# A change to a kernel

A Trainium2 kernel in raw Bass. Each change is traced through the code before it is run; then its result is given, and at the end why.

## The inputs

From the reference program:

~~~python
kernel_name = 'mk_cond_resid_d2_seqx_r4_99b236'
~~~

The reference program's inputs, by name, type and shape:

~~~text
x: float32 [32, 64, 1024]
itok_B_2_6: int32 [32]
condB_codebook: float32 [32]
L0_cond_W_gate: float32 [2752, 1024]
L0_cond_W_up: float32 [2752, 1024]
L0_cond_W_down: float32 [1024, 2752]
L0_cond_A_gate: float32 [1, 16, 16, 1024]
L0_cond_B_gate: float32 [1, 16, 2752, 16]
L0_cond_A_up: float32 [1, 16, 16, 1024]
L0_cond_B_up: float32 [1, 16, 2752, 16]
L0_cond_A_down: float32 [1, 16, 16, 2752]
L0_cond_B_down: float32 [1, 16, 1024, 16]
L1_cond_weight: float32 [1024, 1024]
L1_cond_scale_log: float32 [1024, 8, 1]
L1_cond_lora_A: float32 [64, 1024]
L1_cond_lora_B: float32 [1024, 64]
~~~

## The kernel

This version passes the check below. Parts that the changes do not touch are left out, as marked.

~~~python
import concourse.bass as bass
from concourse import mybir
from contextlib import ExitStack
F32 = mybir.dt.float32
F32R = mybir.dt.float32r
I32 = mybir.dt.int32
U8 = mybir.dt.uint8
ALU = mybir.AluOpType
ACT = mybir.ActivationFunctionType
AX = mybir.AxisListType
P = 128
BATCH, SEQ, H = 32, 64, 1024
F = 2752
RANK, NADAPT = 16, 16
LRANK = 64
NCODE = 32
TG = 512
NG = BATCH * SEQ // TG
BG = TG // SEQ
NPAIR = BG // 2
NB = 3
KT = H // P
NT = F // P
FREST = F - NT * P
FT = NT + 1
FC = 3
HT = H // P
HALF_TG = TG // 2
WARM = 11
EARLY = 6
UNIT = KT * P
# ... lines 32 to 37 stand in the diff
SLOTS = 4
LN_B = FT + HT
PIECES = [(256 * i, 256) for i in range(5)] + [(1280, 384), (1664, 384)]
QCOLS = sum(w for _, w in PIECES)
QW = max(w for _, w in PIECES)
NQ = len(PIECES) * NG
assert QCOLS * NG == KT * H and U_FFN % SLOTS == 0
NPIECE = len(PIECES)
BUFFERS = 2
MID = NCODE // 2
QSTEPS = 5 + 2 * (NCODE - 1) + 4
EXP_STEPS = 27
SETUP_STEPS = 4 + 10 + 2 * 5 + 1
HALF = float(0.5)
LOG2E = 1.4426950408889634
LN2_HI, LN2_LO = 0.693359375, -2.12194440e-4
EXP_POLY = [1.9875691500e-4, 1.3981999507e-3, 8.3334519073e-3, 4.1665795894e-2, 1.6666665459e-1,
            5.0000001201e-1]
ROUND = 12582912.0
def build(nc, x_in, idx_in, code_in, w_in, agu_in, bgu_in, ad_in, bd_in, qw_in, slog_in, qa_in, qb_in,
          mask_gu_in, out):
    ctx = ExitStack()
    with ctx:
        def sb(name, shape, dt=F32):
            return ctx.enter_context(nc.sbuf_tensor(name, shape, dt))
        def sem(name):
            return ctx.enter_context(nc.semaphore(name))
        def dram(name, shape):
            return nc.dram_tensor(name, shape, F32, kind="Internal").ap()
        agu_g = dram("agu_gathered", [NG, 2, P, 2, 4, KT * RANK])
# ... lines 68 to 77 left out
        w_hi = sb("w_hi", [P, SLOTS, UNIT], F32R)
        w_lo = sb("w_lo", [P, SLOTS, UNIT], F32R)
        w_raw = sb("w_raw", [P, 2, UNIT])
# ... lines 81 to 105 left out
        idx_f = x1[0:1, 0, TG - 2 * BATCH:TG].rearrange("p (a n) -> p a n", a=2)
        idx = sb("idx", [1, BATCH], I32)
        def f32(ap):
            return ap.bitcast(F32)
        w_first = gated[:, :, :].rearrange("p a n -> p (a n)")
        b_second = x_raw.rearrange("p a (b n) -> p (a b) n", n=2 * P)[:, 0:NB, :]
        HALVES = (slice(0, UNIT // 2), slice(UNIT // 2, UNIT))
        FIRST_PARTS = (slice(0, 1), slice(1, 2), slice(2, 4), slice(4, 6), slice(6, KT))
        e_all = x1[:, :, :].rearrange("p a n -> p (a n)").rearrange("p (b n) -> p b n", n=KT * H // P)
        e_scale, e_recip, sn, sr, sp_, s1, s2 = (e_all[:, i, :] for i in range(7))
        sx = e_scale
        def bank(name):
            return ctx.enter_context(nc.psum_tensor(name, [P, TG], F32))
        gate_ps = [bank("gate_ps0"), bank("gate_ps1")]
        up_ps = [bank("up_ps0"), bank("up_ps1")]
        t_wide = ctx.enter_context(nc.psum_tensor("t_wide", [P, 2 * TG], F32))
        t_ps = t_wide[:, 0:TG]
        out_ps = [t_wide[:, TG:2 * TG], bank("out_ps1")]
        td_ps = [t_ps, gate_ps[0]]
        code_ps = bank("code_ps")[:, 0:NCODE]
        idx_loaded, code_loaded, masks_loaded = sem("idx_loaded"), sem("code_loaded"), sem("masks_loaded")
        slog_loaded, scale_stored = sem("slog_loaded"), sem("scale_stored")
        a_gathered, b_gathered, d_gathered = sem("a_gathered"), sem("b_gathered"), sem("d_gathered")
        w_loaded = [sem("w_loaded0"), sem("w_loaded1")]
        x_loaded = [sem("x_loaded0"), sem("x_loaded1")]
        b_first_loaded = sem("b_first_loaded")
        w_first_loaded, a_first_rounded = sem("w_first_loaded"), sem("a_first_rounded")
        half_rounded, half_split = sem("half_rounded"), sem("half_split")
        zero_made, table_loaded, t_zeroed = sem("zero_made"), sem("table_loaded"), sem("t_zeroed")
        b_early_gathered, b_rest_gathered = sem("b_early_gathered"), sem("b_rest_gathered")
# ... lines 136 to 141 stand in the diff
        q_ab_rounded, q_ab_split = sem("q_ab_rounded"), sem("q_ab_split")
        x_first_loaded = [sem(f"x_first_loaded{i}") for i in range(len(FIRST_PARTS))]
        x1_loaded = sem("x1_loaded")
        exp_step = sem("exp_step")
        w_rounded, w_split = sem("w_rounded"), sem("w_split")
        x_rounded, x_split = sem("x_rounded"), sem("x_split")
        b_rounded, b_split = sem("b_rounded"), sem("b_split")
        silu_done, act_rounded = sem("silu_done"), sem("act_rounded")
        prod_done, act_split, evac_done = sem("prod_done"), sem("act_split"), sem("evac_done")
        t_masked_s, t_rounded_s, t_rest_s = sem("t_masked_s"), sem("t_rounded_s"), sem("t_rest_s")
        t_summed, t_lower = sem("t_summed"), sem("t_lower")
        t_hi_placed, t_lo_placed = sem("t_hi_placed"), sem("t_lo_placed")
        xsum_done = sem("xsum_done")
        x1_stored, x1_free = sem("x1_stored"), sem("x1_free")
        out_stored = [sem("out_stored0"), sem("out_stored1")]
        out_rest_stored = sem("out_rest_stored")
        unit_done, x_used, delta_done = sem("unit_done"), sem("x_used"), sem("delta_done")
        lora_done = sem("lora_done")
        q_step, weff_stored, piece_stored = sem("q_step"), sem("weff_stored"), sem("piece_stored")
        setup_step, idx_ready, scale_ready = sem("setup_step"), sem("idx_ready"), sem("scale_ready")
        def by_tile(w, slot):
            return w[:, slot, :].rearrange("p (k c) -> p k c", k=KT)
        def is_ad(at):
            return U_AD <= at < U_D
        NARROW = P // 2
        R0, R1, R2, R3 = (slice(32 * j, 32 * j + 32) for j in range(4))
        LEFT, RIGHT = slice(0, P), slice(P, 2 * P)
        B_LO_ROWS, B_LO_OF = slice(P // 2, P), slice(0, NB, 2)
        def lo_hi_place(t, pair):
            return t[R2 if pair % 2 == 0 else R3, 2 * (pair // 2), LEFT if pair % 2 == 0 else RIGHT]
# ... lines 172 to 175 left out
        def a_parts(c):
            for h, w in enumerate((w_hi, w_lo)):
                tiles = by_tile(w, c % SLOTS)
                hi, lo = tiles[:, :, 0:NARROW], tiles[:, :, NARROW:P]
                if is_ad(c):
                    raw = w_raw[:, c % 2, :].rearrange("p (h b k c) -> p h k b c", h=2, k=KT, c=RANK)[:, h, :, :, :]
                    yield hi.rearrange("p k (b c) -> p k b c", c=RANK), lo.rearrange("p k (b c) -> p k b c", c=RANK), raw
                else:
                    raw = w_raw[:, c % 2, :].rearrange("p (m h e k c) -> p h m k e c", m=2, h=2, k=KT, c=RANK)
                    for m in range(2):
                        rows = slice(2 * RANK * m, 2 * RANK * m + 2 * RANK)
                        yield (hi[:, :, rows].rearrange("p k (e c) -> p k e c", c=RANK),
                               lo[:, :, rows].rearrange("p k (e c) -> p k e c", c=RANK), raw[:, h, m, :, :, :])
        t_rest, t_lower_rows = gated[0:NARROW, 0, :], gated[0:NARROW, 1, :]
        def by_pair(t, s):
            return t[:, s * HALF_TG:(s + 1) * HALF_TG].rearrange("r (s n) -> r s n", s=2)
        def by_token(t, s, m):
            return t[0:NARROW, s * HALF_TG:(s + 1) * HALF_TG].rearrange("r (s m n) -> r s m n", s=2, n=SEQ)[:, :, m, :]
        def wide(row, s):
            return t_wide[row:row + NARROW, s * TG:(s + 1) * TG].rearrange("r (s w n) -> r s w n", s=2, w=2)
        def raw_by_tile(c, last):
            return w_raw[:, c % 2, :].rearrange("p (k c) -> p k c", k=KT)
        def loop(engine, end):
            return nc.Fori(0, end, engines=[engine.engine], hint_back_edge=True)
        block = ctx.enter_context(nc.Block())
        @block.sync
        def _(sp):
            def wait(semaphore, value):
                sp.wait_ge(semaphore, value)
                sp.nop(nofuse=True)
            def load_unit(c, half, src):
# ... lines 207 to 212 stand in the diff
                return ad_g[bass.ds(g, 1), s, :, :, :].rearrange("a p b n -> (a p) (b n)")
            def w_eff(o):
                return weff_d[:, :, o * P:(o + 1) * P]
            def load_x(m, j, src):
                wait(x_split, m - 1)
                sp.dma_start(x_raw[:, j % 2, :], src[:, j, :]).then_inc(x_loaded[j % 2], 16)
            def by_row(src, pairs):
                return src[:, :, pairs, :, :].rearrange("a t c r n -> r (a t c) n")
            def load_b(n, src, width):
                wait(b_split, n + 1)
                sp.dma_start(b_raw[R2, :, 0:width], by_row(src, slice(0, 3))).then_inc(b_loaded, 16)
                sp.dma_start(b_raw[R3, :, 0:width], by_row(src, slice(1, 4))).then_inc(b_loaded, 16)
                sp.dma_start(b_raw[R0, B_LO_OF, 0:width], by_row(src, slice(0, 4, 3))).then_inc(b_loaded, 16)
                sp.dma_start(b_raw[R1, B_LO_OF, 0:width], by_row(src, slice(0, 4, 3))).then_inc(b_loaded, 16)
                sp.dma_start(b_raw[0:64, 1, 0:width],
                             src[:, :, 1:3, :, :].rearrange("a t c r n -> (a t c r) n")).then_inc(b_loaded, 16)
            def adapter(g, b):
                return bass.ds(sp.value_load(idx[0:1, bass.ds(g * BG + b, 1)], min_val=0, max_val=NADAPT - 1), 1)
            def gather_a(g, s, b, one):
                sp.dma_start(agu_g[bass.ds(g, 1), bass.ds(s, 1), :, :, b, :].rearrange("a s p m n -> (a s p) m n"),
                             agu_in[one, :, :, :].rearrange("a p m n -> (a p) m n")).then_inc(a_gathered, 16)
            def gather_b(g, s, b, one, part=slice(0, FT), gathered=b_gathered):
                rows, pair = slice(b % 2 * RANK, b % 2 * RANK + RANK), bass.ds(s * 2 + b // 2, 1)
                sp.dma_start(bgu_g[bass.ds(g, 1), part, pair, rows, :].rearrange("a t c k n -> (a t) (c k) n"),
                             bgu_in[one, part, :, :].rearrange("a t k n -> (a t) k n")).then_inc(gathered, 16)
            def gather_d(g, s, b, one):
                rows, pair = slice(b % 2 * RANK, b % 2 * RANK + RANK), bass.ds(s * 2 + b // 2, 1)
                sp.dma_start(ad_g[bass.ds(g, 1), :, :, bass.ds(s * 4 + b, 1), :].rearrange("a t p b n -> (a t) p (b n)"),
                             ad_in[one, :, :, :].rearrange("a t p n -> (a t) p n")).then_inc(d_gathered, 16)
                sp.dma_start(bd_g[bass.ds(g, 1), :, pair, rows, :].rearrange("a t c k n -> (a t) (c k) n"),
                             bd_in[one, :, :, :].rearrange("a t k n -> (a t) k n")).then_inc(d_gathered, 16)
            sp.dma_start(idx_raw[:, :], idx_in).then_inc(idx_loaded, 16)
            for part, loaded in zip(FIRST_PARTS, x_first_loaded):
# ... lines 246 to 248 left out
                sp.dma_start(x_staged[:, part, :], x_in[0, :, part, :]).then_inc(loaded, 16)
            first += [adapter(0, b) for b in range(BG // 2, BG)]
            def load_a_first(s):
                c = U_A + s
                raw = w_raw[:, c % 2, :].rearrange("p (m b n) -> p m b n", m=2, b=BG // 2)
                wait(w_split, c - 1)
                for b in range(BG // 2):
                    sp.dma_start(raw[:, :, b, :],
                                 agu_in[first[s * (BG // 2) + b], :, :, :].rearrange("a p m n -> (a p) m n")).then_inc(w_loaded[c % 2], 16)
            load_a_first(0)
            load_a_first(1)
            def load_b_rows(raw, n, part, loaded):
                for b in part:
                    at = (R3 if b // 2 == 3 else R2).start + b % 2 * RANK
                    sp.dma_start(raw[at:at + RANK, min(b // 2, 2), :],
                                 bgu_in[first[b], n, :, :].rearrange("a r n -> (a r) n")).then_inc(loaded, 16)
            def copy_b(raw, copied):
                sp.dma_start(raw[R3, 0:2, :], raw[R2, 1:3, :]).then_inc(copied, 16)
                sp.dma_start(raw[R0, 0:2, :], raw[R2, 0:2, :]).then_inc(copied, 16)
                sp.dma_start(raw[R1, 0:2, :], raw[R2, 0:3:2, :]).then_inc(copied, 16)
            load_b_rows(b_raw, 0, range(BG), b_first_loaded)
            wait(x_split, 2)
            load_b_rows(b_second, 1, range(BG // 2), b_second_loaded)
            load_unit(5, 0, w_in[5 - U_P, :, :])
            wait(b_first_loaded, 16 * BG)
            copy_b(b_raw, b_loaded)
            load_b_rows(b_second, 1, range(BG // 2, BG), b_second_loaded)
            load_unit(6, 0, w_in[6 - U_P, :, :])
            wait(b_second_loaded, 16 * BG)
            copy_b(b_second, b_second_copied)
            for b in range(BG):
                if b == 1:
# ... lines 281 to 288 stand in the diff
                gather_b(0, b // 4, b % 4, first[b], slice(3, EARLY), b_early_gathered)
            def b_source(g, n):
                if n < FT:
                    return bgu_g[bass.ds(g, 1), n:n + 1, :, :, :]
                return bd_g[bass.ds(g, 1), n - FT:n - FT + 1, :, :, :]
            def ffn(g, last, first_group=False):
                half = g * (U_FFN // 2)
                def before(c):
                    if 41 <= c <= 5 + 2 * NT and c % 2 == 1:
                        q = (c - 5) // 2
                        load_b(g * LN_B + q, b_source(g, q), 2 * P)
                    if 52 <= c <= 73 and (c - 52) % 3 == 0:
                        n = FT + (c - 52) // 3
                        load_b(g * LN_B + n, b_source(g, n), P)
                    if 50 <= c <= 71 and (c - 50) % 3 == 0:
                        j = (c - 50) // 3
                        if last:
                            if j == 0:
                                wait(x1_stored, 16 * HT)
                            load_x((g + 1) * KT + j, j, x1_d[0, :, :, :])
                        else:
                            load_x((g + 1) * KT + j, j, x_in[bass.ds(g + 1, 1), :, :, :].rearrange("a p k n -> (a p) k n"))
                def unit(c):
# ... lines 312 to 317 stand in the diff
                        load_unit(c, half, w_in[c - U_P - FC, :, :])
                    elif last:
                        load_unit(c, half, w_eff(c - U_FFN))
                    elif c < U_FFN + U_A:
                        load_unit(c, half, w_in[c - U_FFN, :, :])
                    elif c < U_FFN + SLOTS:
                        load_unit(c, half, a_gu(g + 1, c - U_FFN - U_A))
                    else:
                        load_unit(c, half, w_in[c - U_FFN - U_P, :, :])
# ... lines 327 to 335 stand in the diff
                                wait(b_early_gathered, 16 * BG)
                            if first_group and i == 0 and k == 2 * (EARLY - 2):
                                wait(b_rest_gathered, 16 * BG)
                            load_b(g * LN_B + q,
                                   bgu_g[bass.ds(g, 1), bass.ds(q, 1), :, :, :], 2 * P)
                        if k % 4 == 1:
                            gather_d(g, i, k // 4, adapter(g, i * 4 + k // 4))
                        if k % 4 == 3 and not last:
                            one = adapter(g + 1, i * 4 + k // 4)
                            gather_a(g + 1, i, k // 4, one)
                            gather_b(g + 1, i, k // 4, one)
                        if first_group and i == 0 and k < BG:
                            gather_b(0, k // 4, k % 4, first[k], slice(EARLY, FT), b_rest_gathered)
                if first_group:
                    for i in range(2):
                        pairs(i)
                else:
                    with loop(sp, 2) as i:
                        pairs(i)
                wait(d_gathered, (g + 1) * (2 * 16 * BG))
                for c in range(40, U_FFN):
                    unit(c)
                if not last:
                    wait(a_gathered, (g + 1) * (16 * BG))
                for c in range(U_FFN, U_FFN + SLOTS):
                    if last:
                        wait_w_eff(c - U_FFN)
                    unit(c)
                if not last:
                    wait(b_gathered, (g + 1) * (16 * BG))
                    load_b((g + 1) * LN_B, b_source(g + 1, 0), 2 * P)
                    unit(U_FFN + 4)
                    unit(U_FFN + 5)
                    unit(U_FFN + 6)
                    load_b((g + 1) * LN_B + 1, b_source(g + 1, 1), 2 * P)
                    unit(U_FFN + 7)
# ... lines 372 to 374 left out
            def second(g, last):
                half = NG * (U_FFN // 2) + g * (HT // 2)
                def store(o, cols=slice(0, TG), extra=0, stored=None):
                    wait(evac_done, (NG + g) * HT + (o + 1 + BUFFERS + extra))
                    sp.dma_start(out[bass.ds(g, 1), o, :, cols].rearrange("a p n -> (a p) n"),
                                 x1[:, o % 2, cols]).then_inc(stored or out_stored[o % 2], 16)
                def load(c):
                    if c < HT:
                        wait_w_eff(c)
                    load_unit(c, half, w_eff(c % HT))
                load(SLOTS)
                load(SLOTS + 1)
# ... lines 387 to 390 left out
                for o in range(HT):
# ... lines 392 to 396 left out
                    c = SLOTS + 2 + o
                    if c < (HT if last else HT + SLOTS):
                        load(c)
                    if o < KT // 2 and not last:
                        part = slice(2 * o, 2 * o + 2)
                        sp.dma_start(x_staged[:, part, :],
                                     x1_d[bass.ds(g + 1, 1), :, part, :].rearrange("a p k n -> (a p) k n")).then_inc(x1_loaded, 16)
            ffn(0, False, True)
            with loop(sp, NG - 2) as g:
                ffn(g + 1, False)
            ffn(NG - 1, True)
            for credited in out_stored:
                sp.sem_inc(credited, 16)
            with loop(sp, NG - 1) as g:
# ... lines 411 to 416 left out
        def _(pool):
            def wait(semaphore, value):
                pool.wait_ge(semaphore, value)
                pool.nop(nofuse=True)
            def load_adapter(g, i, raw=q_b):
                at, width = PIECES[i]
                for rows in (slice(0, LRANK), slice(LRANK, 2 * LRANK)):
                    pool.dma_start(q_a[rows, :], qa_in[:, bass.ds(g * 8 + at // 256, 1), :].rearrange("r a n -> r (a n)")).then_inc(q_ab_loaded, 16)
# ... lines 425 to 482 left out
            def row(g, i, r):
                at, width = PIECES[i]
                return scale_row[r:r + 1, bass.ds(g * QCOLS + at, width)].to_broadcast([P, width])
            def load_piece(g, i):
                at, width = PIECES[i]
                pool.dma_start(q_w[:, 0:width], qw_in[:, bass.ds(g * QCOLS + at, width)]).then_inc(q_loaded, 16)
# ... lines 489 to 500 left out
                    wait(delta_done, n + 1)
                    load_adapter(*after)
                    wait(q_step, n * QSTEPS + (3 + QSTEPS))
                    load_piece(*after)
            def finish(g, last, i):
                n, (at, width) = g * NPIECE + i, PIECES[i]
                wait(q_step, n * QSTEPS + 2 * QSTEPS)
                if i + 1 < NPIECE:
                    load_scale(g, i + 1)
                elif not last:
                    load_scale(g + 1, 0)
                pool.dma_start(weff_flat[:, bass.ds(g * QCOLS + at, width)], q_out[:, 0:width]).then_inc(weff_stored, 16)
                wait(weff_stored, n * 16 + 16)
                pool.sem_inc(piece_stored, 1)
            def ffn(g, last):
                for i in range(5):
                    fetch_after(g, last, i)
                    finish(g, last, i)
                for i in range(5, NPIECE):
                    fetch_after(g, last, i)
                    for j in range((i - 5) * 4, (i - 5) * 4 + 4):
                        store_x1(g * HT + j, j, x1_d[bass.ds(g, 1), :, j, :].rearrange("a p n -> (a p) n"))
                    finish(g, last, i)
            wait(x_split, KT)
            load_piece(0, 0)
            load_scale(0, 0)
            with loop(pool, NG - 1) as g:
                ffn(g, False)
            ffn(NG - 1, True)
        @block.scalar
# ... lines 531 to 538 stand in the diff
                else:
                    done = copy(by_tile(w_hi, c % SLOTS), raw_by_tile(c, last))
                done.then_inc(w_rounded, 1)
            def round_x1(g, j):
                act.wait_ge(evac_done, (NG * HT + g * HT) + (j + 1 + BUFFERS))
                copy(x_hi[:, j, :], x_staged[:, j, :]).then_inc(x_rounded, 1)
            def round_b(n, width):
                act.wait_ge(b_loaded, 16 * (5 * n - 4))
                copy(b_stack[:, :, 0:width], b_raw[:, :, 0:width]).then_inc(b_rounded, 1)
            def round_ab(n, width, raw=q_b):
                act.wait_ge(q_ab_loaded, n * 64 + 64)
                copy(qa_stack[:, :], q_a[:, :]).then_inc(q_ab_rounded, 1)
                copy(qb_hi[:, 0:width], raw[:, 0:width]).then_inc(q_ab_rounded, 1)
            def lower_gu(g, s):
                act.wait_ge(unit_done, g * U_FFN + (U_A + s + 1))
                copy(by_pair(t_lower_rows, s), wide(NARROW, s)[:, :, 0, :]).then_inc(t_lower, 1)
            def round_gu(g, s):
                act.wait_ge(t_summed, 11 * g + 3 * s + 3)
                for m in range(2):
                    nc.scalar.activation(by_token(t_rounded, s, m), by_token(t_rest, s, m), ACT.Copy,
                                         scale=mask_gu[0:NARROW, BG // 2 + m:BG // 2 + m + 1]).then_inc(t_rounded_s, 1)
            def place_hi(g, s):
                act.wait_ge(t_rounded_s, 5 * g + 2 * s + 2)
                for m in range(2):
                    source = f32(by_pair(t_rounded[32 * m:32 * m + 32, :], s))
                    t = t_gu[:, m, :, :]
                    last = copy(t[R0, 0:2, LEFT] if s == 0 else t[R1, 1:3, RIGHT], source)
                    if s == 0 or m == 0:
                        for p in range(2):
                            last = copy(lo_hi_place(t, 2 * s + p), source[:, p, :])
                last.then_inc(t_hi_placed, 1)
            def place_d(g):
                for h in range(2):
                    copy(t_lower_rows[:, h * HALF_TG:(h + 1) * HALF_TG], td_ps[h][NARROW:P, 0:HALF_TG]).then_inc(t_lower, 1)
                act.wait_ge(t_masked_s, 3 * g + 3)
                copy(t_rounded[0:NARROW, :], t_masked[0:NARROW, :]).then_inc(t_rounded_s, 1)
                act.wait_ge(t_rounded_s, 5 * g + 5)
                halves = t_d[:, :, :].rearrange("r a n -> r (a n)").rearrange("r (a n) -> r a n", a=2)
                for p in range(2):
                    source = f32(t_rounded[32 * p:32 * p + 32, :].rearrange("r (s p n) -> r s p n", s=2, p=2)[:, :, p, :])
                    copy(t_d[(R2, R3)[p], B_LO_OF, (LEFT, RIGHT)[p]], source)
                    last = copy((halves[R1, :, 0:P], halves[R0, :, 2 * P:3 * P])[p], source)
                last.then_inc(t_hi_placed, 1)
            def silu_pair(q, k):
                act.wait_ge(act_split, q + 1)
                nc.scalar.activation(gated[:, k % 2, :], gate_ps[k % 2][:, :], ACT.Silu).then_inc(silu_done, 1)
            def round_act(q, k, dst):
                act.wait_ge(prod_done, q + 1 + BUFFERS)
                copy(dst, gated[:, k % 2:k % 2 + 1, :]).then_inc(act_rounded, 1)
            for c in (U_G0, U_UP0):
                act.dma_start(w_raw[:, c, :], w_in[c, :, :]).then_inc(w_loaded[c], 16)
            act.wait_ge(zero_made, 1)
            nc.scalar.activation(amax[:, :], amax[:, :], ACT.Silu).then_inc(table_loaded, 1)
            for part, loaded in zip(FIRST_PARTS, x_first_loaded):
                act.wait_ge(loaded, 16)
                for j in range(part.start, part.stop):
                    copy(x_hi[:, j, :], x_staged[:, j, :]).then_inc(x_rounded, 1)
                if part.start < 2:
                    act.wait_ge(w_loaded[part.start], 16)
                    for half in HALVES:
                        copy(w_hi[:, part.start, half], w_raw[:, part.start, half]).then_inc(half_rounded, 1)
                if part.start == 4:
                    act.dma_start(w_first, w_in[4 - U_P, :, :]).then_inc(w_first_loaded, 16)
            for c in (U_A, U_A + 1):
                act.wait_ge(w_loaded[c % 2], 16 * (1 + BG // 2))
                for hi, _, raw in a_parts(c):
                    copy(hi, raw).then_inc(a_first_rounded, 1)
# ... lines 606 to 612 stand in the diff
                if first:
                    act.wait_ge(w_first_loaded, 16)
                    copy(w_hi[:, 0, :], w_first).then_inc(w_rounded, 5)
                    act.wait_ge(w_split, 5)
                else:
                    round_unit(4, half)
                    round_b(g * LN_B, 2 * P)
                    done(U_UP0)
                    round_unit(5, half)
                lower_gu(g, 0)
                round_gu(g, 0)
                lower_gu(g, 1)
                if first:
                    act.wait_ge(t_zeroed, 1)
                place_hi(g, 0)
                round_gu(g, 1)
                if first:
                    act.wait_ge(b_loaded, 16 * 3)
                    act.wait_ge(b_first_last_copied, 16 * 2)
                    copy(b_stack[:, :, :], b_raw[:, :, :]).then_inc(b_rounded, 1)
                place_hi(g, 1)
                if first:
                    round_unit(5, half)
                round_unit(6, half)
                act.wait_ge(lora_done, g * FT + 1)
                if first:
                    act.wait_ge(b_second_copied, 16 * 3)
                    act.wait_ge(b_second_last_copied, 16 * 2)
                    copy(b_stack[:, :, :], b_second).then_inc(b_rounded, 1)
                else:
                    round_b(g * LN_B + 1, 2 * P)
                silu_pair(g * FT, 0)
# ... lines 645 to 651 stand in the diff
                    act.wait_ge(lora_done, g * FT + q + 1)
                def begin_piece(n, width):
                    act.wait_ge(setup_step, SETUP_STEPS)
                    act.wait_ge(delta_done, n + 1)
                    act.wait_ge(q_step, n * QSTEPS + QSTEPS)
# ... lines 657 to 662 stand in the diff
                        act.wait_ge(b_third_last_copied, 16 * 2)
                        round_b(2, 2 * P)
                        silu_pair(1, 1)
                    for k in range(8):
# ... lines 667 to 673 stand in the diff
                            q = i * 4 + (1 + k // 2)
                            if not ahead or k > 1:
                                paired(q)
# ... lines 677 to 683 stand in the diff
                            round_act(g * FT + q, 1 + k // 2, act_hi[:, bass.ds(q, 1), :])
                        if k == 4:
                            round_ab(g * NPIECE + i + 1, PIECES[at + 1][1])
                if first:
                    pairs(0, 0, (3,), True)
                    with loop(act, 3) as i:
                        pairs(i + 1, 0)
                else:
                    with loop(act, 4) as i:
                        pairs(i, 0)
                pairs(4, 4, (7,))
                done(44)
                round_unit(48, half)
                paired(NT)
                act.wait_ge(act_split, g * FT + NT + 1)
                nc.scalar.activation(gated[FREST:P, 1, :], gate_ps[1][0:FREST, :], ACT.Silu).then_inc(silu_done, 1)
                act.wait_ge(prod_done, g * FT + FT + BUFFERS)
                copy(act_hi[0:FREST, NT, :], gated[0:FREST, 1, :]).then_inc(act_rounded, 1)
                for v in (45, 46):
                    done(v)
                    round_unit(v + 4, half)
                done(47)
# ... lines 706 to 712 stand in the diff
                            j = it * 4 + k // 3
                            act.wait_ge(x_loaded[(k // 3) % 2], 16 * (g * 4 + it * 2 + (k // 3 // 2 + 1)))
                            act.wait_ge(xsum_done, g * HT + (j + 1))
                            copy(x_hi[:, slice(j, j + 1), :], x_raw[:, (k // 3) % 2:(k // 3) % 2 + 1, :]).then_inc(x_rounded, 1)
                        act.wait_ge(unit_done, base + it * 12 + (U_D + 1 + k))
                        if k % 3 == 0:
                            round_b(g * LN_B + it * 4 + (FT + k // 3), P)
                        round_unit(52 + it * 12 + k, half, last)
# ... lines 721 to 727 stand in the diff
                        for k in range(KT - 1):
                            act.wait_ge(x_used, g * (KT - 1) + (k + 1))
                            round_x1(g, k)
                    act.wait_ge(unit_done, base + (v + 1))
                    if v == HT - 1 and not last:
                        round_x1(g, v)
                    if v < HT - SLOTS or not last:
                        round_unit(SLOTS + v, half, True)
            opening(0, True)
            gate_up(0, True)
            with loop(act, NG - 1) as g:
                down(g, False)
                opening(g + 1)
                gate_up(g + 1)
            down(NG - 1, True)
            with loop(act, NG - 1) as g:
                second(g, False)
            second(NG - 1, True)
        @block.vector
        def _(dve):
            def step(n, ins):
                ins.then_inc(setup_step, 1)
                dve.wait_ge(setup_step, n)
            nc.vector.memset(amax[:, :], 0.0)
            nc.vector.memset(f32(t_rounded[:, :]), 0.0).then_inc(zero_made, 1)
            for credited in (prod_done, act_split, evac_done):
                dve.sem_inc(credited, BUFFERS)
            dve.sem_inc(b_split, 1)
            dve.sem_inc(q_step, QSTEPS)
            dve.wait_ge(idx_loaded, 16)
# ... lines 758 to 763 left out
            def split_unit(c, u, last=False):
                dve.wait_ge(w_rounded, u + 1)
                if not last and (is_ad(c) or is_a(c % U_FFN)):
                    for hi, lo, raw in a_parts(c):
                        done = nc.vector.tensor_tensor(lo, raw, f32(hi), ALU.subtract)
                else:
                    done = nc.vector.tensor_tensor(by_tile(w_lo, c % SLOTS), raw_by_tile(c, last),
                                                   f32(by_tile(w_hi, c % SLOTS)), ALU.subtract)
                done.then_inc(w_split, 1)
            def split_x(m, j, at, staged=False):
                dve.wait_ge(x_rounded, m + 1)
                src = x_staged[:, j:j + 1, :] if staged else x_raw[:, j % 2:j % 2 + 1, :]
                nc.vector.tensor_tensor(x_lo[:, at, :], src, f32(x_hi[:, at, :]),
# ... lines 777 to 810 left out
            for j in range(KT):
                split_x(j, j, slice(j, j + 1), staged=True)
                if j < 2:
                    for n, half in enumerate(HALVES):
                        dve.wait_ge(half_rounded, 2 * j + n + 1)
                        nc.vector.tensor_tensor(w_lo[:, j, half], w_raw[:, j, half], f32(w_hi[:, j, half]),
                                                ALU.subtract).then_inc(w_split if n else half_split, 1)
            halves = 0
            for c in (U_A, U_A + 1):
# ... lines 820 to 823 left out
                last.then_inc(w_split, 1)
# ... lines 825 to 908 left out
            def join_gu(g, s):
                dve.wait_ge(unit_done, g * U_FFN + (U_A + s + 1))
# ... lines 911 to 978 left out
            def opening(g, first=False):
                base = g * U_FFN
                def done(v):
                    dve.wait_ge(unit_done, base + (v + 1))
                done(U_G0)
                if first:
                    dve.wait_ge(w_rounded, 5)
                    nc.vector.tensor_tensor(w_lo[:, 0, :], w_first, f32(w_hi[:, 0, :]), ALU.subtract).then_inc(w_split, 1)
# ... lines 987 to 1016 left out
            def gate_up(g, first=False):
                base = g * U_FFN
                def done(v):
                    dve.wait_ge(unit_done, base + (v + 1))
                def pairs(i, at, b_first=(), ahead=False):
# ... lines 1022 to 1025 left out
                    for k in range(8):
# ... lines 1027 to 1029 left out
                        if k % 2 == 1:
# ... lines 1031 to 1035 left out
                            elif not ahead or k > 1:
                                product(g * FT + q, 1 + k // 2)
                                split_b(g * LN_B + q + 1, 2 * P)
                            split_act(g * FT + q, 1 + k // 2, bass.ds(q, 1))
                        if not at:
                            share(steps, k, 8)
                        elif k < 6:
# ... lines 1043 to 1060 left out
                for v in (45, 46):
                    done(v)
                    split_unit(v + 4, base + v + 4)
                done(47)
                place_d(g)
                split_unit(51, base + 51)
            def down(g, last):
                base = g * U_FFN
# ... lines 1069 to 1085 left out
            def second(g, last):
                base = NG * U_FFN + g * HT
                m = (NG + 1) * KT + g * KT
                for v in range(HT):
# ... lines 1090 to 1105 left out
                    if v < HT - SLOTS or not last:
                        split_unit(SLOTS + v, base + SLOTS + v, True)
# ... lines 1108 to 1118 left out
        def _(pe):
# ... lines 1120 to 1124 left out
            def unit(slot, out_ap, moving, start=True, stop=False, tiles=KT, wait=None, mark=None):
                for k in range(tiles):
# ... lines 1127 to 1131 left out
                    last = three(out_ap, w_hi[0:n, slot, cols], w_lo[0:n, slot, cols], m_hi, m_lo,
# ... lines 1133 to 1136 left out
            def stacked(out_ap, slot, k, stop=False):
                cols = slice(k * P, (k + 1) * P)
                mm(out_ap, w_hi[:, slot, cols], act_hi[:, NT, :], start=False, stop=False)
# ... lines 1140 to 1153 left out
            def gate(base, c, q, k):
                pe.wait_ge(w_split, base + c + 1)
                pe.wait_ge(prod_done, q + 1)
                unit(c % SLOTS, gate_ps[k % 2][:, :], x_moving).then_inc(unit_done, 1)
            def up(base, c, k):
                pe.wait_ge(w_split, base + c + 1)
                unit(c % SLOTS, up_ps[k % 2][:, :], x_moving).then_inc(unit_done, 1)
# ... lines 1161 to 1164 left out
            def first_units():
                gate0, up0 = (U_G0, gate_ps[0]), (U_UP0, up_ps[0])
                def piece(c, out_ap, at, n):
# ... lines 1168 to 1170 left out
                    for k, cols in tiles:
                        pe.wait_ge(x_rounded, k + 1)
                        mm(out_ap[:, :], w_hi[:, c, cols], x_hi[:, k, :], start=k == 0, stop=False)
                    if early:
                        pe.wait_ge(half_split, c + 1)
                    else:
                        pe.wait_ge(w_split, c + 1)
                    for k, cols in tiles:
                        mm(out_ap[:, :], w_lo[:, c, cols], x_hi[:, k, :], start=False, stop=False)
                    for k, cols in tiles:
                        pe.wait_ge(x_split, k + 1)
                        last = mm(out_ap[:, :], w_hi[:, c, cols], x_lo[:, k, :], start=False, stop=False)
# ... lines 1183 to 1191 left out
            def next_units(g):
                base = g * U_FFN
                pe.wait_ge(w_split, base + (U_G0 + 1))
                pe.wait_ge(prod_done, g * FT + 1)
                unit(U_G0 % SLOTS, gate_ps[0][:, :], x_moving,
                     wait=lambda k: pe.wait_ge(x_split, g * KT + (k + 1))).then_inc(unit_done, 1)
                up(base, U_UP0, 0)
            def ffn(g, last_group):
                base = g * U_FFN
                pe.wait_ge(evac_done, g * HT + 1)
                for s in range(2):
                    pe.wait_ge(w_split, base + (U_A + s + 1))
                    for h, w in enumerate((w_hi, w_lo)):
# ... lines 1205 to 1229 left out
                for s in range(FC):
                    c = U_AD + s
                    pe.wait_ge(w_split, base + c + 1)
                    for k in range(min(KT, FT - s * KT)):
# ... lines 1234 to 1236 left out
                        for h, w in enumerate((w_hi, w_lo)):
                            cols = slice(h * HALF_TG, (h + 1) * HALF_TG)
                            if t < NT:
                                last = mm(td_ps[h][:, :], w[:, c % SLOTS, tile], act_both[:, t:t + FT + 1:FT, cols],
                                          start=t == 0, stop=False)
                            else:
                                last = mm(td_ps[h][:, 0:HALF_TG], w[:, c % SLOTS, tile], act_hi[:, NT, cols],
                                          start=False, stop=True)
                    last.then_inc(unit_done, 1)
                with loop(pe, 2) as it:
                    for k in range(12):
# ... lines 1248 to 1251 left out
                        pe.wait_ge(w_split, base + it * 12 + (c + 1))
                        if s == 0:
                            pe.wait_ge(evac_done, n + 1)
                        last = unit(c % SLOTS, out_ps[jj % 2][:, :], lambda k: act_moving(s * KT + k), start=s == 0,
                                    tiles=min(KT, NT - s * KT))
                        if s == 2:
                            last = stacked(out_ps[jj % 2][:, :], c % SLOTS, NT - s * KT)
# ... lines 1259 to 1268 left out
            def second(g, last):
                base = NG * U_FFN + g * HT
                for o in range(HT):
                    pe.wait_ge(w_split, base + o + 1)
                    pe.wait_ge(evac_done, g * HT + (NG * HT + o + 1))
                    def wait(k):
                        pe.wait_ge(x_split, NG * KT + g * KT + (k + 1))
# ... lines 1276 to 1278 left out
                    if last and o == HT - 1:
                        for h in range(2):
                            cols = slice(h * HALF_TG, (h + 1) * HALF_TG)
                            unit(o % SLOTS, (out_ps[o % 2], gate_ps[0])[h][:, cols], lambda k: (x_hi[:, k, cols], x_lo[:, k, cols]),
                                 stop=True).then_inc(unit_done, 1)
                    else:
                        unit(o % SLOTS, out_ps[o % 2][:, :], x_moving, stop=True, wait=wait if o == 0 else None,
# ... lines 1286 to 1296 left out
def kernel(**inputs):
# ... lines 1298 to 1310 left out
    whole = NT * P
    FP = FC * KT * P
    gate, up = tiles(w_gate[:whole], KT, NT), tiles(w_up[:whole], KT, NT)
# ... lines 1314 to 1331 left out
    arrays = {
# ... lines 1333 to 1335 left out
        "w_in": units,
# ... lines 1337 to 1355 left out
~~~

## The check

Each version is built for the chip and then run in the instruction-level simulator with its race detector on. The run must end, and the outputs must be finite and agree with the reference within bounds. A version can fail by a data race, a semaphore race, a deadlock, NaN or inf, wrong values, a read of memory that it has not written, or a refusal by the build. The simulator fills memory that was never written with NaN and refuses most reads of bytes that still belong to an earlier tile. The race detector takes semaphore waits and drains, with what follows from them, as order. Queue order serves between TensorE's matmuls and transposes, except in the row-tile case below; on another engine it does not order a compute instruction's write after an earlier compute instruction's read, whatever the distance. It also counts as data races, when nothing orders them, two engines on one PSUM bank and 32-partition quadrant, reads included; two matmuls from different row tiles of one tiling mode into one bank and quadrant; and two Pool instructions in which different Q7 cores both read or both write the same 16 partitions, the cores being counted from each operand's start partition. A wait on an engine's compute instruction covers its earlier compute instructions. Most reads of SBUF or PSUM bytes last written under another tensor's name are refused, padding included.

## Change 1, to the kernel above

~~~diff
--- before.py
+++ after.py
@@ -32,6 +32,7 @@
 U_G0, U_UP0, U_A, U_P = 0, 1, 2, 2
 U_M = U_P + 2 * NT
 MORE_LOADS = BG // 2 - 1
+F_PAIRS = 18
 U_AD = U_M + 1
 U_D = U_AD + FC
 U_FFN = U_D + FC * HT
@@ -136,6 +137,7 @@
         b_third_loaded, b_third_last_copied = sem("b_third_loaded"), sem("b_third_last_copied")
         b_second_loaded, b_second_copied = sem("b_second_loaded"), sem("b_second_copied")
         b_first_last_copied, b_second_last_copied = sem("b_first_last_copied"), sem("b_second_last_copied")
+        pair_loaded = sem("pair_loaded")
         b_loaded, q_loaded, q_ab_loaded = sem("b_loaded"), sem("q_loaded"), sem("q_ab_loaded")
         q_scale_loaded = sem("q_scale_loaded")
         q_begun = sem("q_begun")
@@ -207,6 +209,9 @@
                 if half is not None:
                     wait(w_split, half * 2 + (c - 1))
                 sp.dma_start(w_raw[:, c % 2, :], src).then_inc(w_loaded[c % 2], 16)
+            def load_two(c, half, src):
+                wait(w_split, half * 2 + c)
+                sp.dma_start(w_raw[:, 0:2, :], src.rearrange("a p n -> p a n")).then_inc(pair_loaded, 16)
             def a_gu(g, s):
                 return agu_g[bass.ds(g, 1), s, :, :, :, :].rearrange("a p m b n -> (a p) (m b n)")
             def a_d(g, s):
@@ -281,8 +286,6 @@
                     wait(b_split, 2)
                     load_b_rows(b_raw, 2, range(BG), b_third_loaded)
                     load_unit(7, 0, w_in[7 - U_P, :, :])
-                if b == 3:
-                    load_unit(8, 0, w_in[8 - U_P, :, :])
                 if b == 5:
                     wait(b_third_loaded, 16 * BG)
                     copy_b(b_raw, b_loaded)
@@ -312,6 +315,9 @@
                     before(c)
                     if U_AD <= c < U_D:
                         load_unit(c, half, a_d(g, c - U_AD))
+                    elif c < 8 + 2 * F_PAIRS:
+                        if c % 2 == 0:
+                            load_two(c, half, w_in[c - U_P:c - U_P + 2, :, :])
                     elif c < U_D:
                         load_unit(c, half, w_in[c - U_P, :, :])
                     elif c < U_FFN:
@@ -327,9 +333,8 @@
                 def pairs(i):
                     for k in range(16):
                         done = first_group and i == 0 and k == 0
-                        if not done:
-                            load_unit(8 + k, half + i * 8,
-                                      w_in[bass.ds(i * 16 + (8 + k - U_P), 1), :, :].rearrange("a p n -> (a p) n"))
+                        if k % 2 == 0:
+                            load_two(8 + k, half + i * 8, w_in[bass.ds(i * 16 + (8 + k - U_P), 2), :, :])
                         if k % 2 == 0 and not done:
                             q = i * 8 + (2 + k // 2)
                             if first_group and i == 0 and k == 2:
@@ -531,8 +536,12 @@
         def _(act):
             def copy(dst, src):
                 return nc.scalar.activation(dst, src, ACT.Copy)
+            def round_two(c, pairs_before, k):
+                act.wait_ge(pair_loaded, 16 * (pairs_before + (k // 2 + 1)))
+                copy(by_tile(w_hi, c % SLOTS), raw_by_tile(c, False)).then_inc(w_rounded, 1)
             def round_unit(c, half, last=False):
-                act.wait_ge(w_loaded[c % 2], 16 * (half + (c // 2 + 1 + MORE_LOADS - (c % 2 == 0))))
+                less = F_PAIRS if c >= 8 + 2 * F_PAIRS and not last else 0
+                act.wait_ge(w_loaded[c % 2], 16 * (half + (c // 2 + 1 + MORE_LOADS - less - (c % 2 == 0))))
                 if not last and (is_ad(c) or is_a(c % U_FFN)):
                     for hi, _, raw in a_parts(c):
                         done = copy(hi, raw)
@@ -606,7 +615,7 @@
                 if c == U_A:
                     round_ab(0, PIECES[0][1], q_b_first)
             def opening(g, first=False):
-                base, half = g * U_FFN, g * (U_FFN // 2)
+                base, half = g * U_FFN, g * (U_FFN // 2 - F_PAIRS)
                 def done(v):
                     act.wait_ge(unit_done, base + (v + 1))
                 done(U_G0)
@@ -645,7 +654,7 @@
                 round_act(g * FT, 0, act_hi[:, 0:1, :])
                 round_unit(7, half)
             def gate_up(g, first=False):
-                base, half = g * U_FFN, g * (U_FFN // 2)
+                base, half = g * U_FFN, g * (U_FFN // 2 - F_PAIRS)
                 def done(v):
                     act.wait_ge(unit_done, base + (v + 1))
                 def paired(q):
@@ -657,6 +666,11 @@
                     nc.scalar.activation(q_delta[:, 0:width], t_ps[:, 0:width], ACT.Copy, scale=HALF)
                     copy(q_acc2[:, 0:width], code[:, MID:MID + 1].to_broadcast([P, width]))
                     copy(q_acc[:, 0:width], code[:, 0:1].to_broadcast([P, width])).then_inc(q_begun, 1)
+                def round_next(i, at, k):
+                    if 8 + at * 8 + k < 8 + 2 * F_PAIRS:
+                        round_two(8 + at * 8 + k, g * F_PAIRS + i * 4, k)
+                    else:
+                        round_unit(8 + at * 8 + k, half)
                 def pairs(i, at, b_first=(), ahead=False):
                     if ahead:
                         paired(1)
@@ -667,7 +681,7 @@
                         late = k in b_first
                         act.wait_ge(unit_done, base + i * 8 + (5 + k))
                         if not late:
-                            round_unit(8 + at * 8 + k, half + (i - at) * 4)
+                            round_next(i, at, k)
                         if k == 0:
                             begin_piece(g * NPIECE + i, 256)
                         if k % 2 == 1:
@@ -677,7 +691,7 @@
                             if late:
                                 round_b(g * LN_B + q + 1, 2 * P)
                                 silu_pair(g * FT + q, 1 + k // 2)
-                                round_unit(8 + at * 8 + k, half + (i - at) * 4)
+                                round_next(i, at, k)
                             elif not ahead or k > 1:
                                 silu_pair(g * FT + q, 1 + k // 2)
                                 round_b(g * LN_B + q + 1, 2 * P)
@@ -706,7 +720,7 @@
                 place_d(g)
                 round_unit(51, half)
             def down(g, last):
-                base, half = g * U_FFN, g * (U_FFN // 2)
+                base, half = g * U_FFN, g * (U_FFN // 2 - F_PAIRS) - (F_PAIRS if last else 0)
                 for it in range(2):
                     for k in range(12):
                         if k % 3 == 2:
@@ -721,7 +735,7 @@
                         if k == 7 and not (last and it):
                             round_ab(g * NPIECE + it + 6, PIECES[(it + 6) % NPIECE][1])
             def second(g, last):
-                base, half = NG * U_FFN + g * HT, NG * (U_FFN // 2) + g * (HT // 2)
+                base, half = NG * U_FFN + g * HT, NG * (U_FFN // 2 - F_PAIRS) + g * (HT // 2)
                 for v in range(HT):
                     if v == HT - 1 and not last:
                         act.wait_ge(x1_loaded, g * (16 * KT // 2) + 16 * KT // 2)
~~~

### Trace

1. Inventory, in diff order.
 - `F_PAIRS = 18` is a new constant.
 - `pair_loaded` is a new semaphore.
 - `load_two` is one DMA into `w_raw[:, 0:2, :]`, behind `w_split`.
 - `load_unit(8, ...)` at `b == 3` is removed.
 - `unit(c)` loads pairs for c < 44.
 - `pairs(i)` on SP loads pairs at even k.
 - `round_two` and `less` are new on ScalarE.
 - `half` changes in `opening`, `gate_up`, `down` and `second`.
 - `round_next` replaces two `round_unit` calls.

2. Constants. NT = 21, FT = 22, U_P = 2, U_M = 44, U_AD = 45, U_D = 48, U_FFN = 72, NG = 4, BG = 8, MORE_LOADS = 3. Then 8 + 2 * F_PAIRS = 44, so units 8..43 go in 18 pairs. SP's two trips of 16 cover 8..39 with 16 DMAs. `for c in range(40, U_FFN)` issues `load_two` at 40 and 42. That makes 18 per group, and unit 44 is a single load.

3. Is the source right? Unit c reads `w_in[c - U_P]`. `load_two(8 + k, ..., w_in[bass.ds(i * 16 + (8 + k - U_P), 2), :, :])` takes rows c-2 and c-1 of `w_in`, which are units c and c+1. The rearrange `"a p n -> p a n"` gives [128, 2, 1024], matching `w_raw[:, 0:2, :]`. c is even, so c lands in half 0 and c+1 in half 1, which is what `raw_by_tile(c, ...)` reads through c % 2. The SBUF side keeps partitions in dim 0 and the last dim is contiguous in 4 KiB runs, so descriptor counts are small. By the Trainium skill's DMA page only the SBUF side may not step partitions in later dims, and it does not here.

4. Can the pair DMA overwrite live raw data? `wait(w_split, half * 2 + c)` requires units 0..c-1 of the group to be split. First pair: w_split >= 8, so unit 6 (half 0) and unit 7 (half 1) are split. Middle, i = 1, k = 0: half + 8 doubled is +16, so 24, units up to 23. Last, c = 42: units up to 41. VectorE's `split_unit` waits on `w_rounded`, so ScalarE's read is covered too. The pair DMA follows every reader.

5. Unit 44 after pair 42/43: `load_unit` waits for w_split at 43, so unit 42 is split and half 0 is free. Unit 42 was rounded only after the full pair count, so the pair DMA has landed. Unit 45 waits for 44, so unit 43 is split. No overlap.

6. Could `pair_loaded` be met by the wrong increments? The DMA page warns about two DMAs in flight on one semaphore. Pair n+1 is issued only after both units of pair n are split, and these were rounded after `act.wait_ge(pair_loaded, 16 * n)` passed. So only one pair is in flight at any time, and all sixteen increments of the earlier one have arrived.

7. ScalarE thresholds for pairs. `round_two(..., g * F_PAIRS + i * 4, k)` waits for g*18 + 4i + k//2 + 1. Unit 8: 1. Unit 9: 1. Unit 23 (i = 1, k = 7): 8, and pair 22/23 is the eighth. Unit 40 (i = 4, at = 4, k = 0): 17; unit 43: 18. Group 1 unit 8: 19. All agree. The slot is c % 4, with i*8 a multiple of 4, and `unit_done` before it is unchanged.

8. ScalarE thresholds for singles, half 0 in group 0. Loads are unit 0 (1), unit 2 (4), unit 6 (1), unit 44 (1): 7. Formula for c = 44: 22 + 1 + 3 - 18 - 1 = 7. Half 1: units 1, 3 (4), 5, 7, 45 make 8; formula 22 + 1 + 3 - 18 = 8. Unit 72 in `down`: 36 + 1 + 3 - 18 - 1 = 21; loads are 7 plus the even units 46..72 (14), making 21. Group 1, c = 4: half = 18, giving 18 + 2 + 1 + 3 - 1 = 23, and unit 76 is load 23. Good.

9. The last group. `round_unit(52 + it * 12 + k, half, last)` with last true has `less` = 0, but `half` subtracts 18 itself, the same total. `second`: half = 4 * 18 + 4g with `less` = 0 because last is True. Each group adds 18 per half, so c = 4 gives 72 + 2 + 1 + 2 = 77, the same as 5 + 72 by the count in step 8. Nothing is off by one. Units 44..47 in `round_next` use plain `half`, and the old term (i - at) * 4 was 0 there.

10. Deadlock suspicion: SP now blocks one split later than before. Does unit c-1's split need anything SP issues afterwards? ScalarE at odd k = 2m+1 rounds unit 9+2m, then `round_b(2+m)`. So rounding unit 9+2m needs b blocks up to 1+m, or 2+m where k is in `b_first`; in the first group block 2 is rounded ahead of unit 8, so unit 9 needs it too. SP reaches `load_two(10 + 2m)` having issued at k = 2m the block q = 2+m. First group, late k = 3 (unit 11, b 3): b 3 is issued at SP k = 2, after `load_two(10)`, which only needs units 8 and 9. Unit 11's data is already in that pair. SP then waits at `load_two(12)` with both supplied.

11. First group start: `load_two(8)` needs unit 7 split. Unit 7 is loaded at b == 1 and rounded in `opening` after `copy(b_stack, b_second)`, whose copies SP issued earlier; the senders of `b_second_last_copied` are left out and untouched. The third block's copy is issued at b == 5, before the pair. Removing the wait at b == 3 only loosens SP.

12. Trip boundary and tail. Load 24 needs unit 23, which needs b up to 8; SP has issued up to 9. c = 40 needs unit 39 (m = 15), b 16; SP issued 17. c = 42 needs unit 41, b 17; `before(41)` issued 18, since `before(c)` still runs for odd c. Late k = 7 of `pairs(4, 4, (7,))` is unit 47 with b 21: `load_b` for 21 is at c = 47, ahead of unit 47's load, as before. Groups 1 to 3, k = 0: local unit 7 needs b 0 and 1, both issued before `unit(U_FFN + 7)`.

13. Does `load_b` itself block? It waits for block q-1 = 1 + k/2 to be split, which ScalarE rounds after unit 7+k (block 1, and in the first group blocks 2 and 3, before it), and unit 7+k is already split at that point. It needs PE work of earlier units only. VectorE's `pairs` lines are left out; the printed part mirrors ScalarE with `split_b(... q + 1)` in the odd steps.

14. Legality. `done` still guards `load_b`, and `bass.ds` with an integer is already used with `first_group`. One extra semaphore is small beside the 256 on the core, of which some are reserved. No SBUF or PSUM growth.

15. Weighing. No fault was met. The riskiest new access is the DMA into both halves of `w_raw` while unit c-1 may still be read; `wait(w_split, half * 2 + c)` closes it. The remaining doubt is the left-out VectorE ordering behind the stricter wait. The forecast is a pass.

Verdict before the run: it passes the check (chance of passing: 88 in 100).

### Result

The version passed the check. It also gave the right result on a Trainium2 chip.

## Why change 1 passed

A near version failed with a data race:

~~~text
RaceCondition: Single-core race (core 0)
WRITE(w_raw) without proper synchronization with prior op WRITE(w_raw) that updates pair_loaded to 304, but this WRITE only waited on pair_loaded >= 288. Both are SDMA packets (numbered per (queue, engine) ring, over the whole run, in the order their producers registered them): prior is packets on HWDGE queue of SP (qSPDynamicHW) engines 0,1,2,3,4,5,6,7,8,9,10,11,12,13,14,15 (#201 on engine 0); current is packets on HWDGE queue of SP (qSPDynamicHW) engines 0,1,2,3,4,5,6,7,8,9,10,11,12,13,14,15 (#207 on engine 0): same ring (engine 0), but no packet from #201 up to (not including) #207 carries  [cut]
[cut]
~~~

From that version to this one:

~~~diff
--- before.py
+++ after.py
@@ -33,5 +33,5 @@
 U_M = U_P + 2 * NT
 MORE_LOADS = BG // 2 - 1
-F_PAIRS = 20
+F_PAIRS = 18
 U_AD = U_M + 1
 U_D = U_AD + FC
@@ -667,4 +667,9 @@
                     copy(q_acc2[:, 0:width], code[:, MID:MID + 1].to_broadcast([P, width]))
                     copy(q_acc[:, 0:width], code[:, 0:1].to_broadcast([P, width])).then_inc(q_begun, 1)
+                def round_next(i, at, k):
+                    if 8 + at * 8 + k < 8 + 2 * F_PAIRS:
+                        round_two(8 + at * 8 + k, g * F_PAIRS + i * 4, k)
+                    else:
+                        round_unit(8 + at * 8 + k, half)
                 def pairs(i, at, b_first=(), ahead=False):
                     if ahead:
@@ -677,5 +682,5 @@
                         act.wait_ge(unit_done, base + i * 8 + (5 + k))
                         if not late:
-                            round_two(8 + at * 8 + k, g * F_PAIRS + i * 4, k)
+                            round_next(i, at, k)
                         if k == 0:
                             begin_piece(g * NPIECE + i, 256)
@@ -687,5 +692,5 @@
                                 round_b(g * LN_B + q + 1, 2 * P)
                                 silu_pair(g * FT + q, 1 + k // 2)
-                                round_two(8 + at * 8 + k, g * F_PAIRS + i * 4, k)
+                                round_next(i, at, k)
                             elif not ahead or k > 1:
                                 silu_pair(g * FT + q, 1 + k // 2)
~~~

A pair DMA fills both halves of `w_raw`, so no single load may follow until its full count has been awaited. The easiest break is the edge between pairs and singles. With `F_PAIRS = 18`, pairs cover units 8 to 43. `load_unit` for 44 waits for 43 splits, which covers unit 42. ScalarE rounded unit 42 only after `pair_loaded` reached 16 * 18 = 288, so the last pair has landed. Unit 45 waits for 44 splits.

The near version had 20, so the branch `c < 8 + 2 * F_PAIRS` also took unit 44, and `load_two` wrote half 1 as well. That is pair 19, which brings the count to 304. Units 45 to 47 still match `U_AD <= c < U_D` first. The likely second write is therefore `load_unit` for 45, into half 1. Its wait for 44 splits proves only units up to 43, hence 288. These are the message's two numbers.

`round_next` matches ScalarE to this: from 44 on it uses `round_unit` on `w_loaded`. The near version's `round_two` expected 20 pairs where SP issues 19; whether that would hang is not run.

The deciding rule is on the DMA skill page and in the message: the same ring does not order two DMA writes; a wait for the full completion count does.

The trace in hindsight. The forecast was right. Step 5 decided it, with the one-pair-in-flight argument of step 6 and the counts of steps 7 to 9. Recounted: 18 pairs; 7 and 8 single loads at units 44 and 45; 21 at unit 72; 23 at unit 76; 77 in `second`. Step 13 rested partly on VectorE lines that are left out, and step 11 on unseen senders; the pass settles both doubts for the simulator, and the reported chip run gave the right result. The trace ranked `wait(w_split, half * 2 + c)` as the riskiest place, whereas the near version broke at the first single load after the pairs, which step 5 had closed.

To carry over. When one DMA replaces loads into two alternating halves, check at the last pair that the next single load into each half waits on work that itself waited for that pair's full count, and that loader and consumer switch at the same unit.
